# A change to a kernel

A Trainium2 kernel in raw Bass. Each change is traced through the code before it is run; then its result is given, and at the end why.

## The inputs

The reference program's inputs, by name, type and shape:

~~~text
x: float32 [16, 128, 256]
ctx_2048: float32 [16, 128, 256]
L0_xattn_Wq: float32 [512, 256]
L0_xattn_Wk: float32 [256, 64]
L0_xattn_Wv: float32 [256, 64]
L0_xattn_Wsk: float32 [256, 64]
L0_xattn_Wsv: float32 [256, 64]
L0_xattn_Wo: float32 [256, 256]
L0_ffn_w1: float32 [1024, 256]
L0_ffn_w2: float32 [256, 1024]
~~~

## The kernel

This version passes the check below. Parts that the changes do not touch are left out, as marked.

~~~python
from contextlib import ExitStack
import concourse.bass as bass
from concourse import mybir
F32 = mybir.dt.float32
BF16 = mybir.dt.bfloat16
U16 = mybir.dt.uint16
ALU = mybir.AluOpType
ACT = mybir.ActivationFunctionType
AX = mybir.AxisListType
P = 128
HID = 256
H = 32
HK = 8
G = H // HK
D = HID // H
BLK = 32
NI = P // BLK
# ... lines 18 to 21 left out
WIN = WIN_S + WIN_A
NB = 16
NPAIR = NB // 2
DFF = 1024
LN_EPS = 1e-5
Q_EPS = 1e-5
MAGIC = 1.5 * 2.0 ** 23
WINDOW = ((W_SSM, WIN_S + BLK), (BLK, WIN), (0, WIN), (0, WIN))
# ... lines 30 to 32 left out
DATA_ROWS = NCOMB * D
MASK_ROW = 64
SCORE_ROWS = 96
DH = D * HK
# ... lines 37 to 69 left out
    at = MASK_ROW - DATA_ROWS
# ... lines 71 to 78 left out
def xattn_ffn(nc, x_d, ctx_d, wq_d, wk_d, wv_d, wsk_d, wsv_d, wo_d, w1_d, w2_d, qc_d, kc_d, id_d, out_d, v_d):
    with ExitStack() as stack:
        def sb(name, shape, dt=F32):
            return stack.enter_context(nc.sbuf_tensor(name, shape, dt))
        def sem(name):
            return stack.enter_context(nc.semaphore(name))
        def sem2(name):
            return [sem(f"{name}_{i}") for i in range(2)]
        x_all = sb("x_all", [P, NB, HID])
        ctx_in = sb("ctx_in", [P, 2, 2, HID])
        xn = sb("xn", [P, 2, HID])
        act_t = sb("act_t", [P, 4, 2 * P])
# ... lines 91 to 98 stand in the diff
        q_split = sb("q_split", [DH, 3, 2 * NI, G, BLK], BF16)
        q_rest = sb("q_rest", [DH, 2 * NI, G, BLK])
        k_split = sb("k_split", [P, 3, 2, W_SSM + P], BF16)
        k_rest = sb("k_rest", [P, 2, P])
        k_win = sb("k_win", [DH, 3, 2, NI, WIN], BF16)
        q_aug = sb("q_aug", [P, 2, HK, 2, NI, G * BLK], BF16)
        k_aug = sb("k_aug", [P, 2, HK, 2, NI, WIN], BF16)
# ... lines 106 to 110 left out
        probs = sb("probs", [P, 2, 8, 512])
# ... lines 112 to 120 left out
        stats_x1 = sb("stats_x1", [P, NB, 6])
        x1_now = sb("x1_now", [P, HID])
        mv1 = sb("mv1", [P, NB, 2])
        mv2 = sb("mv2", [P, NB, 2])
        rstd1 = sb("rstd1", [P, NB])
        rstd2 = sb("rstd2", [P, NB])
# ... lines 127 to 133 stand in the diff
        bank_pv = psum[:, 4, :]
        bank_tr = psum[:, 5, :]
# ... lines 136 to 162 stand in the diff
        ctx_in_s, qk_moved, v_stored, v_staged, m_moved = map(sem2, ("ctx_loaded", "qk_moved", "v_stored", "v_staged", "m_moved"))
        (wo_zero, wq_ready, wk_ready, ident_ready, const_ready, v_zero, ln1_stats, ln1_rstd, xn_ready,
         act_t_done, act_t_out, q_proj, q_high, q_rest_s, q_parts, k_proj, k_high, k_rest_s, k_parts,
         v_proj, v_out, v_ready, s_done, s_max, nm_step, nm_ready, nm_t_done, nm_t_out, st_done, exp_done,
         pv_done, den_ready, o_ready, wo_done, x1_ready, ln2_stats, ln2_agg, q_mid, k_mid, bn_step, bn2_step, k_low, turn_done, quotient, x1_kept, ones_ready, rows_step) = (sem(n) for n in (
             "wo_zero", "wq_ready", "wk_ready", "ident_ready", "const_ready", "v_zero", "ln1_stats", "ln1_rstd", "xn_ready",
             "act_t_done", "act_t_out", "q_proj", "q_high", "q_rest_s", "q_parts", "k_proj", "k_high", "k_rest_s",
# ... lines 170 to 180 stand in the diff
            if not isinstance(value, int) or value > 0:
                eng.wait_ge(s, value)
        def token_tile(buf, n):
            if isinstance(n, int):
                return buf[:, n, :]
            return buf[:, bass.ds(n, 1), :].rearrange("p o f -> p (o f)")
        def column(buf, n):
            if isinstance(n, int):
                return buf[:, n:n + 1]
            return buf[:, bass.ds(n, 1)]
        def active(it, p, u):
# ... lines 192 to 195 left out
            return J < NPAIR, 0 <= s < NB, 0 <= s - 1 < NB, 0 <= s - 2 < NB
        def run(eng, body, first=1, last=4):
# ... lines 198 to 200 left out
            with eng.Fori(first, last) as it:
                body(it, 0)
                body(it, 1)
# ... lines 204 to 214 stand in the diff
            sp.dma_start(x_all[:, 0:2, :], x_d[0:2].rearrange("b t d -> t b d")).then_inc(x_first, 16)
            sp.dma_start(ctx_in[:, 0], ctx_d[0:2].rearrange("b t d -> t b d")).then_inc(ctx_in_s[0], 16)
            sp.dma_start(wkv_raw[:, 0:2, 0, :], wsk_d.rearrange("(k p) n -> p k n", p=P)).then_inc(wkv_in, 16)
            sp.dma_start(wkv_raw[:, 2:4, 0, :], wk_d.rearrange("(k p) n -> p k n", p=P)).then_inc(wkv_in, 16)
            sp.dma_start(wkv_raw[:, 0:2, 1, :], wsv_d.rearrange("(k p) n -> p k n", p=P)).then_inc(wkv_in, 16)
            sp.dma_start(wkv_raw[:, 2:4, 1, :], wv_d.rearrange("(k p) n -> p k n", p=P)).then_inc(wkv_in, 16)
            sp.dma_start(x_all[:, 2:NB, :], x_d[2:NB].rearrange("b t d -> t b d")).then_inc(x_rest, 16)
# ... lines 222 to 225 left out
            def tables(par, done):
                for b in range(2):
                    sp.dma_start(q_aug[DATA_ROWS:ALL_ROWS, par, :, b].rearrange("p h i q -> p h (i q)").bitcast(U16),
                                 qc_d).then_inc(done, 16)
                sp.dma_start(k_aug[DATA_ROWS:ALL_ROWS, par].rearrange("p h b i w -> p (h b) (i w)").bitcast(U16),
                             kc_d.unsqueeze(1).to_broadcast([CONST_ROWS, 2 * HK, NI * WIN])).then_inc(done, 16)
            tables(0, tab_in)
            def body(it, p):
                J = 2 * it + p
                if not (isinstance(J, int) and J + 1 >= NPAIR):
                    wait(sp, act_t_done, 2 * J)
# ... lines 237 to 242 stand in the diff
                    wait(sp, st_done, 8 * (2 * J - 2))
                    for r in range(NCOMB):
                        sp.dma_start(q_aug[D * r:D * r + D, p].rearrange("d h b i q -> d (h b i q)"),
                                     q_split[:, Q_PART[r]].rearrange("p n g q -> p (n g q)")).then_inc(qk_moved[p], 16)
                    wait(sp, k_parts, J + 1)
                    for r in range(NCOMB):
                        sp.dma_start(k_aug[D * r:D * r + D, p].rearrange("d h b i w -> d (h b i w)"),
# ... lines 250 to 256 left out
                    stage = v_stage[:].rearrange("p l b n -> p l (b n)")
                    for src in range(2):
                        sp.dma_start(stage[64 * src:64 * src + 64, 0:3, :],
                                     v_rows(p, src, [[V_ROW, 2 * BLK], [BLK * V_ROW, NI - 1], [1, V_ROW]])).then_inc(v_staged[p], 16)
                    for half in range(2):
                        part = stage[64 * half:64 * half + 64]
                        sp.dma_start(part[:, 3, :], v_d[p, :, 0:BLK, :]).then_inc(v_staged[p], 16)
# ... lines 264 to 275 stand in the diff
                    n = 2 * it + p
# ... lines 277 to 283 stand in the diff
                wait(pe, xn_ready, 2 * J + b + 1)
                wait(pe, ctx_in_s[p], 16 * (it + 1))
                wait(pe, act_t_out, 2 * J + b)
                wait(pe, nm_t_out, 2 * J - 2)
                for c in range(4):
                    src = ctx_in[:, p, b, :] if c < 2 else xn[:, b, :]
                    mm = pe.transpose(bank_tr[:, c * P:(c + 1) * P], src[:, (c % 2) * P:(c % 2 + 1) * P], ident[:])
                mm.then_inc(act_t_done, 1)
            def project_q(c, J):
# ... lines 293 to 295 left out
                for k in range(4):
                    mm = pe.matmul(bank_q[:, 256 * c:256 * c + 256], wq[:, k, c, :], act_t[:, k, :],
# ... lines 298 to 362 left out
            PIECES = [(0, 0, 1, 0), (0, 1, 2, 0), (0, 2, 3, 0), (0, 3, 1, 1), (1, 0, 2, 1), (1, 1, 3, 1),
                      (1, 2, 0, 2), (1, 3, 2, 3), (1, 3, 3, 4)]
            def values(n, par_v, par_p, b, t, J):
# ... lines 366 to 370 left out
                for c in range(4):
# ... lines 372 to 377 left out
                    mm = pe.matmul(out, sta, mov, start=(n == 0), stop=(n == len(PIECES) - 1), skip_group_check=True,
# ... lines 379 to 381 left out
            def project_out(t, J):
                wait(pe, o_ready, START + t + 1)
                wait(pe, q_rest_s, min(J + 1, NPAIR) if isinstance(J, int) else J + 1)
                wait(pe, x1_ready, START + t)
                for g in range(G):
                    mm = pe.matmul(bank_q[:, 0:HID], o_t[:, g, :], wo[:, g, :], start=(g == 0), stop=(g == G - 1))
                mm.then_inc(wo_done, 1)
            def body(it, p):
                J = 2 * it + p
                for u in range(2):
# ... lines 392 to 397 stand in the diff
                        if k < 8 and has_s:
                            scores(k, s, 1 - p, u)
                        if 1 <= k <= 3 and has_v:
                            for n in range(3 * k - 3, 3 * k):
                                values(n, p, u, u, pv, J)
                        if u == 0 and has_a:
# ... lines 404 to 409 left out
                        if u == 1 and has_a and k == 3:
                            project_v(J)
                        if k >= 4 and has_t:
# ... lines 413 to 455 stand in the diff
                            sta = xq_t[:, n, k, :]
                        else:
                            sta = xq_t[:, bass.ds(n, 1), k, :].rearrange("p o t -> p (o t)")
# ... lines 459 to 487 stand in the diff
            act.dma_start(wq_raw[:], wq_d.rearrange("(k p) n -> p k n", p=P)).then_inc(wq_in, 16)
            act.wait_ge(wo_zero, 1)
# ... lines 490 to 493 left out
            def body(it, p):
# ... lines 495 to 530 left out
                for u in range(2):
                    has_a, has_s, has_t, has_v = active(it, p, u)
                    s = 2 * J - 2 + u
                    for k in range(1, 12):
                        if u == 0 and has_a and k in (1, 2):
                            empty_transposes(k - 1)
                        if u == 0 and has_a and k == 4:
                            high_part_of_q()
                        if u == 0 and has_a and k == 5:
                            high_part_of_k()
                        if u == 1 and has_a and k == 3:
                            v_from_bank()
                        if has_t and k >= 4:
# ... lines 544 to 598 stand in the diff
                nc.gpsimd.tensor_scalar(dst[:, n0:n1], mv[:, n0:n1, 1], LN_EPS, None, ALU.add).then_inc(step, 1)
                pool.wait_ge(step, base)
                nc.gpsimd.tensor_tensor(dst[:, n0:n1], dst[:, n0:n1], neg_half[:, n0:n1], ALU.pow).then_inc(done, 1)
            pool.wait_ge(ln1_stats, 2)
            rstd(rstd1, mv1, 0, 2, bn_step, ln1_rstd, 1)
# ... lines 604 to 609 left out
            for e in range(2):
                for c in range(4):
                    nc.gpsimd.memset(mains[:, :, 2 * c + e, 16 + 8 * e:24 + 8 * e], 1.0)
                for left in range(3):
                    own = lefts[:, :, left, :, 16 + 8 * e:24 + 8 * e]
                    last = nc.gpsimd.tensor_scalar(own, own, 1.0, rows_of[:, left, e:e + 1], ALU.mult, ALU.add)
# ... lines 616 to 623 stand in the diff
                wait(pool, v_staged[K], 96 * (it + (p + 1) // 2))
                wait(pool, pv_done, START + 2 * J - 4)
                for e in range(2):
                    for i in range(3):
                        src = v_stage[:, i].rearrange("p b (c e d) -> p b c e d", c=4, e=2)[:, :, :, e, :]
                        dst = v_main[:, K, :, i].rearrange("p b (c e) m -> p b c e m", e=2)[:, :, :, e, 8 * e:8 * e + 8]
                        nc.gpsimd.tensor_tensor(dst, src, ones[:, 0:64].rearrange("p (b c d) -> p b c d", b=2, c=4), ALU.mult)
                    for left in range(3):
                        src = v_stage[:, 3 + min(left, 1)].rearrange("p b (c e d) -> p b c e d", c=4, e=2)[:, :, :, e, :]
                        last = nc.gpsimd.tensor_scalar(v_left[:, K, :, left, :, 8 * e:8 * e + 8], src,
                                                       rows_of[:, left, e:e + 1], None, ALU.mult)
                last.then_inc(v_ready, 1)
            def body(it, p):
                J = 2 * it + p
                if not isinstance(J, int) or J < NPAIR:
# ... lines 639 to 645 left out
                    nc.gpsimd.tensor_tensor(q_split[:, 2].rearrange("p n g q -> p (n g q)"), flat, mid,
                                            ALU.subtract).then_inc(q_parts, 1)
                    wait(pool, k_rest_s, J + 1)
                    wait(pool, k_parts, J)
                    nc.gpsimd.tensor_tensor(k_split[:, 1, 0, W_SSM:], k_rest[:, 0, :], ones[:], ALU.mult)
                    nc.gpsimd.tensor_scalar(k_split[:, 1, 1, W_SSM:], k_rest[:, 1, :], 1.0, None, ALU.mult).then_inc(k_mid, 1)
# ... lines 652 to 680 stand in the diff
                nc.vector.bn_stats(stats[:], x_all[:, n, :]).then_inc(nm_step, 1)
                dve.wait_ge(nm_step, 2 + n)
                nc.vector.bn_aggr(mv1[:, n, :], stats[:]).then_inc(ln1_stats, 1)
                dve.wait_ge(ln1_stats, n + 1)
# ... lines 685 to 777 left out
            def body(it, p):
                J = 2 * it + p
                for u in range(2):
                    has_a, has_s, has_t, has_v = active(it, p, u)
                    s = 2 * J - 2 + u
# ... lines 783 to 799 stand in the diff
                            rest_of_k(J)
                    if has_s:
# ... lines 802 to 881 stand in the diff
    import numpy as _np
    import concourse.bacc as _bacc
# ... lines 884 to 901 left out
~~~

## The check

Each version is built for the chip and then run in the instruction-level simulator with its race detector on. The run must end, and the outputs must be finite and agree with the reference within bounds. A version can fail by a data race, a semaphore race, a deadlock, NaN or inf, wrong values, a read of memory that it has not written, or a refusal by the build. The simulator fills memory that was never written with NaN and refuses most reads of bytes that still belong to an earlier tile.

## Change 1, to the kernel above

~~~diff
--- before.py
+++ after.py
@@ -91,8 +91,10 @@
         ident = sb("ident", [P, P])
         ident_b = sb("ident_b", [P, P], BF16)
         ones = sb("ones", [P, P])
-        wq_raw = sb("wq_raw", [P, 4, HID])
-        wq = sb("wq", [P, 4, 2, P])
+        magics = sb("magics", [P, 64])
+        wq_both = sb("wq_both", [P, 2, 4, HID])
+        wq_raw = wq_both[:, 0]
+        wq = wq_both[:, 1].rearrange("p k (c m) -> p k c m", c=2)
         wkv_raw = sb("wkv_raw", [P, 4, 2, HK * D])
         wk = sb("wk", [P, 4, HK * D])
         wo = sb("wo", [P, G, HID])
@@ -127,7 +129,10 @@
         small = sb("small", [P, 24])
         rows_of = sb("rows_of", [P, 3, 2])
         neg_half = sb("neg_half", [P, NB])
-        ffn_s = sb("ffn_s", [P, 4, NB])
+        nmr2 = sb("nmr2", [P, NB])
+        w1_t = sb("w1_t", [P, 2, DFF], BF16)
+        w2_t = sb("w2_t", [P, 8, HID], BF16)
+        ffn_s = sb("ffn_s", [P, 5, NB])
         psum = stack.enter_context(nc.psum_tensor("psum", [P, 8, 512], F32))
         bank_s = [psum[:, 0, :], psum[:, 1, :]]
         bank_t = [psum[:, 2, :], psum[:, 3, :]]
@@ -136,27 +141,23 @@
         bank_q = psum[:, 6, :]
         bank_k = psum[:, 7, :]
         bank_tr_b = bank_tr.bitcast(BF16)
-        k0 = k_aug[:, 0].rearrange("p a b c d -> p (a b c d)")
+        pr0 = probs[:, 0].rearrange("p a b -> p (a b)")
+        pr1 = probs[:, 1].rearrange("p a b -> p (a b)")
+        w1_raw = pr0[:, 0:2048]
+        w2_raw = pr0[:, 2048:4096]
+        w1_q = pr1[:, 0:1024].bitcast(BF16).rearrange("p (a d) -> p a d", a=8)
+        w2_q = pr1[:, 1024:2048].bitcast(BF16).rearrange("p (a f) -> p a f", a=2)
+        junk = pr1[:, 2048:4096]
+        xn2 = act_t
+        xq = xn[:].rearrange("p b d -> p (b d)").bitcast(BF16).rearrange("p (n d) -> p n d", n=4)
+        xq_t = wq_both[:].rearrange("p a k d -> p (a k d)").bitcast(BF16).rearrange("p (n k t) -> p n k t", n=NB, k=2)
+        q1 = q_aug[:, 1].rearrange("p a b c d -> p (a b c d)")
         k1 = k_aug[:, 1].rearrange("p a b c d -> p (a b c d)")
-        q0 = q_aug[:, 0].rearrange("p a b c d -> p (a b c d)")
-        q1 = q_aug[:, 1].rearrange("p a b c d -> p (a b c d)")
-        pr = probs[:].rearrange("p a b c -> p (a b c)")
-        w1_raw = k0[:, 0:4096].bitcast(F32)
-        w2_raw = k0[:, 4096:8192].bitcast(F32)
-        w1_t = k0[:, 8192:10240].rearrange("p (k f) -> p k f", k=2)
-        w2_t = pr[:, 7168:8192].bitcast(BF16).rearrange("p (f d) -> p f d", f=8)
-        w_tmp = q0[:, 0:4096].bitcast(F32)
-        w1_q = q0[:, 4096:6144].rearrange("p (a d) -> p a d", a=8)
-        w2_q = q0[:, 6144:8192].rearrange("p (a f) -> p a f", a=2)
-        xn2 = k1[:, 0:8192].bitcast(F32).rearrange("p (n d) -> p n d", n=NB)
-        xq = pr[:, 5120:7168].bitcast(BF16).rearrange("p (n d) -> p n d", n=NB)
         h_act = q1[:, 0:4096].bitcast(F32).rearrange("p (s f) -> p s f", s=2)
         h_rnd = q1[:, 4096:8192].bitcast(F32).rearrange("p (s f) -> p s f", s=2)
-        h_q = pr[:, 0:1024].bitcast(BF16).rearrange("p (s f) -> p s f", s=2)
-        h_t = pr[:, 1024:2048].bitcast(BF16).rearrange("p (s f t) -> p s f t", s=2, f=8)
-        xq_t = pr[:, 2048:4096].bitcast(BF16).rearrange("p (n k t) -> p n k t", n=NB, k=2)
-        y_out = pr[:, 4096:4608].rearrange("p (s d) -> p s d", s=2)
-        junk = pr[:, 0:2048]
+        h_q = k1[:, 0:2048].rearrange("p (s f) -> p s f", s=2)
+        h_t = k1[:, 2048:4096].rearrange("p (s f t) -> p s f t", s=2, f=8)
+        y_out = k1[:, 4096:5120].bitcast(F32).rearrange("p (s d) -> p s d", s=2)
         x_first, x_rest, id_in, tab_in, wq_in, wkv_in, wo_in = (sem(n) for n in (
             "x_first", "x_rest", "id_in", "tab_in", "wq_in", "wkv_in", "wo_in"))
         tab2_in, w12_in = sem("tab2_in"), sem("w12_in")
@@ -170,11 +171,14 @@
              "k_parts", "v_proj", "v_out", "v_ready", "s_done", "s_max", "nm_step", "nm_ready", "nm_t_done", "nm_t_out",
              "st_done", "exp_done", "pv_done", "den_ready", "o_ready", "wo_done", "x1_ready", "ln2_stats", "ln2_agg", "q_mid", "k_mid",
              "bn_step", "bn2_step", "k_low", "turn_done", "quotient", "x1_kept", "ones_ready", "rows_step"))
-        (w_sq, w_sum, w_rms, w_rms2, w_tmp_s, w_quant, w_trans, w_trans_out, ln2_rstd, ln2_step, xq_ready, xq_trans, xq_t_out,
-         h_done, h_gelu, h_max, h_scale_s, h_round, h_quant, h_trans, h_t_out, y_mm, y_ready) = (sem(n) for n in (
-             "w_sq", "w_sum", "w_rms", "w_rms2", "w_tmp_s", "w_quant", "w_trans", "w_trans_out", "ln2_rstd", "ln2_step",
-             "xq_ready", "xq_trans", "xq_t_out", "h_done", "h_gelu", "h_max", "h_scale_s", "h_round", "h_quant",
-             "h_trans", "h_t_out", "y_mm", "y_ready"))
+        (w_sq, w_sum, w_ms, w_rms, w_scale, w1_step, w2_step, w1_quant, w2_quant, w_trans, w_trans_out, ln2_step, ln2_factor,
+         xn2_ready, xq_step, xq_scale, xn2_round, xq_ready, xq_trans, xq_t_out,
+         h_done, h_gelu, h_max, h_floor, h_scale, h_round, h_quant, h_undo, h_trans, h_t_act, h_t_dve, y_mm, y_ready) = (
+             sem(n) for n in (
+                 "w_sq", "w_sum", "w_ms", "w_rms", "w_scale", "w1_step", "w2_step", "w1_quant", "w2_quant", "w_trans",
+                 "w_trans_out", "ln2_step", "ln2_factor", "xn2_ready", "xq_step", "xq_scale", "xn2_round", "xq_ready",
+                 "xq_trans", "xq_t_out", "h_done", "h_gelu", "h_max", "h_floor", "h_scale", "h_round", "h_quant",
+                 "h_undo", "h_trans", "h_t_act", "h_t_dve", "y_mm", "y_ready"))
         y_stored = sem2("y_stored")
         START = 1
         def wait(eng, s, value):
@@ -204,11 +208,31 @@
             for it in range(last, 5):
                 body(it, 0)
                 body(it, 1)
+        def run_ffn(step, extra, eng):
+            for i in range(4):
+                step(i // 2, i % 2)
+                extra(i)
+            with eng.Fori(2, NB // 2) as it:
+                step(it, 0)
+                step(it, 1)
+            for i in range(NB, NB + 3):
+                step(i // 2, i % 2)
+        def tile_of(it, p, lag):
+            n = 2 * it + p - lag
+            if isinstance(n, int) and not 0 <= n < NB:
+                return None
+            return n, (p + lag) % 2, it + (p - lag) // 2
         def q_out(gl, c):
             return bank_q[DH * gl:DH * gl + DH, 2 * P * c:2 * P * c + 2 * P].rearrange("p (n q) -> p n q", q=BLK)
         def key_windows(rows, first, blocks, width):
             a = rows[:, :, first:first + width]
             return bass.AP(tensor=a.tensor, offset=a.offset, ap=[a.ap[0], a.ap[1], [BLK, blocks], [1, width]])
+        def ternary(engine, eng, raw, which, dst, stepped, done):
+            engine.tensor_scalar(raw, raw, small[:, 4 + which:5 + which], MAGIC, ALU.mult, ALU.add).then_inc(stepped, 1)
+            eng.wait_ge(stepped, 1)
+            engine.tensor_scalar(raw, raw, MAGIC - 1.0, MAGIC + 1.0, ALU.max, ALU.min).then_inc(stepped, 1)
+            eng.wait_ge(stepped, 2)
+            engine.tensor_scalar(dst.rearrange("p a d -> p (a d)"), raw, MAGIC, None, ALU.subtract).then_inc(done, 1)
         block = stack.enter_context(nc.Block())
         @block.sync
         def _(sp):
@@ -237,6 +261,10 @@
                     sp.dma_start(ctx_in[:, 1 - p], ctx_d[bass.ds(2 * J + 2, 2)].rearrange("b t d -> t b d")).then_inc(
                         ctx_in_s[1 - p], 16)
                 if isinstance(J, int) and J == 0:
+                    sp.dma_start(w1_raw.rearrange("p (a d) -> p a d", a=8), w1_d.rearrange("(a p) d -> p a d", p=P)).then_inc(
+                        w12_in, 16)
+                    sp.dma_start(w2_raw.rearrange("p (a f) -> p a f", a=2), w2_d.rearrange("(a p) f -> p a f", p=P)).then_inc(
+                        w12_in, 16)
                     tables(1, tab2_in)
                 if not (isinstance(J, int) and J >= NPAIR):
                     wait(sp, q_parts, J + 1)
@@ -264,12 +292,6 @@
                         sp.dma_start(part[:, 4, :],
                                      v_d[p, 0:1, BLK * half:BLK * half + BLK, :].to_broadcast([2, BLK, V_ROW])).then_inc(
                                          v_staged[p], 16)
-                if isinstance(J, int) and J == NPAIR:
-                    sp.wait_ge(st_done, 8 * (NB - 2))
-                    sp.dma_start(w1_raw.rearrange("p (a d) -> p a d", a=8), w1_d.rearrange("(a p) d -> p a d", p=P)).then_inc(
-                        w12_in, 16)
-                    sp.dma_start(w2_raw.rearrange("p (a f) -> p a f", a=2), w2_d.rearrange("(a p) f -> p a f", p=P)).then_inc(
-                        w12_in, 16)
             run(sp, body, 1, 3)
             with sp.Fori(0, NB // 2) as it:
                 for p in range(2):
@@ -277,7 +299,7 @@
                     sp.wait_ge(y_ready, n + 1)
                     sp.dma_start(out_d[bass.ds(n, 1)].rearrange("o t d -> (o t) d"), y_out[:, p, :]).then_inc(y_stored[p], 16)
             for p in range(2):
-                sp.wait_ge(y_stored[p], 16 * (NB // 2))
+                sp.wait_ge(y_stored[p], 16 * (START + NB // 2))
         @block.tensor
         def _(pe):
             def transposes(b, it, p, J):
@@ -392,6 +414,9 @@
                     has_a, has_s, has_t, has_v = active(it, p, u)
                     s = 2 * J - 2 + u
                     t, pv = s - 1, s - 2
+                    at = (J, u) if isinstance(J, int) else None
+                    if at == (1, 1):
+                        transpose_weights()
                     if has_s and u == 0:
                         wait(pe, qk_moved[1 - p], 192 * (it + (p + 1) // 2))
                     for k in range(12):
@@ -413,43 +438,62 @@
                             if k == 4:
                                 wait(pe, m_moved[1 - u], 16 * (J if u == 1 else J - 1))
                             scores_t(k - 4, t, (1 - p) if u == 1 else p, 1 - u)
-                        if k == 8 and has_v:
+                        if at == (NPAIR, 1) and k == 4:
+                            transpose_xq(0)
+                        if at == (NPAIR + 1, 0) and k == 4:
+                            transpose_xq(1)
+                        if at == (NPAIR + 1, 1) and k == 4:
+                            transpose_xq(2)
+                        if k == 6 and has_v:
                             project_out(pv, J)
                     if has_s:
                         maxima(s, J)
+                    if at == (0, 0):
+                        pe.wait_ge(w_sq, 2)
+                        pe.matmul(bank_pv[:, 0:2], ones[:], small[:, 0:2], start=True, stop=True).then_inc(w_sum, 1)
+            def transpose_weights():
+                for m in range(4):
+                    if m < 2:
+                        pe.wait_ge(w2_quant, 1)
+                    else:
+                        pe.wait_ge(w1_quant, 1)
+                    wait(pe, w_trans_out, max(m - 2, 0))
+                    dst = psum[:, 2 + m % 3, :].bitcast(BF16)
+                    for a in range(8):
+                        src = w2_q[:, m, P * a:P * a + P] if m < 2 else w1_q[:, a, P * (m - 2):P * (m - 2) + P]
+                        mm = pe.transpose(dst[:, P * a:P * a + P], src, ident_b[:])
+                    mm.then_inc(w_trans, 1)
+                pe.wait_ge(w_trans_out, 4)
+            def transpose_xq(g):
+                pe.wait_ge(xq_ready, g + 1)
+                pe.wait_ge(v_out, NPAIR)
+                wait(pe, xq_t_out, g)
+                dst = bank_k.bitcast(BF16)
+                for a in range(8):
+                    mm = pe.transpose(dst[:, P * a:P * a + P], xq[:, a // 2, P * (a % 2):P * (a % 2) + P], ident_b[:])
+                mm.then_inc(xq_trans, 1)
             pe.wait_ge(id_in, 16)
             pe.wait_ge(ident_ready, 1)
             pe.wait_ge(wq_ready, 1)
             pe.wait_ge(wk_ready, 1)
-            pe.wait_ge(v_zero, 1)
             def body_guarded(it, p):
                 J = 2 * it + p
                 if isinstance(J, int) and J == 1:
                     pe.wait_ge(tab_in, 48)
                     pe.wait_ge(wo_in, 128)
+                    pe.wait_ge(v_zero, 1)
                 if isinstance(J, int) and J == 1:
                     pe.wait_ge(tab2_in, 48)
                 body(it, p)
             run(pe, body_guarded)
-            pe.wait_ge(w_sq, 2)
-            pe.matmul(bank_k[:, 0:2], ones[:], small[:, 0:2], start=True, stop=True).then_inc(w_sum, 1)
-            for m in range(4):
-                pe.wait_ge(w_quant, 1 if m < 2 else 2)
-                dst = psum[:, m, :].bitcast(BF16)
-                for a in range(8):
-                    src = w1_q[:, a, P * m:P * m + P] if m < 2 else w2_q[:, m - 2, P * a:P * a + P]
-                    mm = pe.transpose(dst[:, P * a:P * a + P], src, ident_b[:])
-                mm.then_inc(w_trans, 1)
-            for m in range(4):
-                pe.wait_ge(xq_ready, m // 2 + 1)
-                dst = psum[:, 4 + m, :].bitcast(BF16)
-                for a in range(8):
-                    mm = pe.transpose(dst[:, P * a:P * a + P], xq[:, 4 * m + a // 2, P * (a % 2):P * (a % 2) + P], ident_b[:])
-                mm.then_inc(xq_trans, 1)
-            pe.wait_ge(w_trans_out, 4)
-            pe.wait_ge(xq_t_out, 4)
+            pe.wait_ge(s_max, 8 * NB)
+            pe.wait_ge(exp_done, 8 * NB)
+            pe.wait_ge(o_ready, START + NB)
+            pe.wait_ge(x1_ready, START + NB)
+            pe.wait_ge(nm_t_out, NB)
             def up(n, slot):
                 wait(pe, h_gelu, n - 1)
+                wait(pe, xq_t_out, n // 4 + 1 if isinstance(n, int) else 4)
                 for half in range(2):
                     for k in range(2):
                         if isinstance(n, int):
@@ -459,29 +503,31 @@
                         mm = pe.matmul(psum[:, 2 * slot + half, :], sta, w1_t[:, k, 512 * half:512 * half + 512],
                                        start=(k == 0), stop=(k == 1))
                 mm.then_inc(h_done, 1)
-            def down(n, slot):
+            def turn(n, slot):
                 wait(pe, h_quant, n + 1)
-                wait(pe, h_t_out, n)
-                dst = psum[:, 4, :].bitcast(BF16)
+                wait(pe, h_t_act, n - 1)
+                wait(pe, h_t_dve, n - 1)
+                dst = psum[:, 4 + slot, :].bitcast(BF16)
                 for f in range(8):
                     mm = pe.transpose(dst[:, P * f:P * f + P], h_q[:, slot, P * f:P * f + P], ident_b[:])
                 mm.then_inc(h_trans, 1)
-                wait(pe, h_t_out, n + 1)
-                wait(pe, y_ready, n)
+            def down(n, slot):
+                wait(pe, h_t_act, n + 1)
+                wait(pe, h_t_dve, n + 1)
+                wait(pe, y_ready, n - 1)
                 for f in range(8):
-                    mm = pe.matmul(psum[:, 6, 0:HID], h_t[:, slot, f, :], w2_t[:, f, :], start=(f == 0), stop=(f == 7))
+                    mm = pe.matmul(psum[:, 6 + slot, 0:HID], h_t[:, slot, f, :], w2_t[:, f, :], start=(f == 0), stop=(f == 7))
                 mm.then_inc(y_mm, 1)
-            def tiles(it):
-                for p in range(2):
-                    down(2 * it + p, p)
-                    up(2 * it + p + 2, p)
-            up(0, 0)
-            up(1, 1)
-            tiles(0)
-            with pe.Fori(1, NB // 2 - 1) as it:
-                tiles(it)
-            down(NB - 2, 0)
-            down(NB - 1, 1)
+            def step(it, p):
+                for lag, stage in ((0, up), (2, turn), (3, down)):
+                    tile = tile_of(it, p, lag)
+                    if tile:
+                        stage(*tile[:2])
+            def extra(i):
+                if i == 3:
+                    transpose_xq(3)
+                    pe.wait_ge(xq_t_out, 4)
+            run_ffn(step, extra, pe)
         @block.scalar
         def _(act):
             act.dma_start(ident[:], id_d).then_inc(id_in, 16)
@@ -544,55 +590,89 @@
                             exponents(k - 4, s - 1, 1 - u)
                     if has_s:
                         max_rows(u, s)
+                    at = (J, u) if isinstance(J, int) else None
+                    if at == (0, 0):
+                        act.wait_ge(w12_in, 32)
+                        nc.scalar.activation(junk, w1_raw, ACT.Square, accum_out=small[:, 0:1]).then_inc(w_sq, 1)
+                        act.wait_ge(w_sq, 1)
+                        nc.scalar.activation(junk, w2_raw, ACT.Square, accum_out=small[:, 1:2]).then_inc(w_sq, 1)
+                    if at == (1, 0):
+                        weights_out()
+                    if at == (NPAIR, 0):
+                        normalise_x1(0)
+                        round_xn2(0)
+                    if at == (NPAIR, 1):
+                        xq_t_from_bank(0)
+                        normalise_x1(1)
+                        round_xn2(1)
+                    if at == (NPAIR + 1, 0):
+                        xq_t_from_bank(1)
+                        normalise_x1(2)
+                        round_xn2(2)
+                    if at == (NPAIR + 1, 1):
+                        xq_t_from_bank(2)
+            def weights_out():
+                for m in range(4):
+                    act.wait_ge(w_trans, m + 1)
+                    src = psum[:, 2 + m % 3, :].bitcast(BF16)
+                    if m < 2:
+                        dst, src = w2_t[:, :, P * m:P * m + P], src.rearrange("p (f d) -> p f d", f=8)
+                    else:
+                        dst = w1_t[:, m - 2, :]
+                    nc.scalar.activation(dst, src, ACT.Copy).then_inc(w_trans_out, 1)
+            def normalise_x1(g):
+                act.wait_ge(ln2_factor, 1 if g < 3 else 2)
+                act.wait_ge(x1_kept, 4 * g + 4)
+                act.wait_ge(v_proj, NPAIR)
+                wait(act, xq_ready, g)
+                for n in range(4 * g, 4 * g + 4):
+                    ins = nc.scalar.activation(xn2[:, n % 4, :], x_all[:, n, :], ACT.Identity, bias=nmr2[:, n:n + 1],
+                                               scale=rstd2[:, n:n + 1])
+                ins.then_inc(xn2_ready, 1)
+            def round_xn2(g):
+                act.wait_ge(xq_scale, g + 1)
+                for n in range(4 * g, 4 * g + 4):
+                    ins = nc.scalar.activation(xn2[:, n % 4, :], xn2[:, n % 4, :], ACT.Identity, bias=magic,
+                                               scale=ffn_s[:, 4, n:n + 1])
+                ins.then_inc(xn2_round, 1)
+            def xq_t_from_bank(g):
+                act.wait_ge(xq_trans, g + 1)
+                nc.scalar.activation(xq_t[:, 4 * g:4 * g + 4].rearrange("p n k t -> p (n k t)"), bank_k.bitcast(BF16),
+                                     ACT.Copy).then_inc(xq_t_out, 1)
+            magic = small[:, 20:21]
             run(act, body)
-            act.wait_ge(w12_in, 32)
-            act.wait_ge(pv_done, START + NB)
-            nc.scalar.activation(junk, w1_raw, ACT.Square, accum_out=small[:, 0:1]).then_inc(w_sq, 1)
-            act.wait_ge(w_sq, 1)
-            nc.scalar.activation(junk, w2_raw, ACT.Square, accum_out=small[:, 1:2]).then_inc(w_sq, 1)
-            act.wait_ge(w_sq, 2)
-            for m in range(4):
-                act.wait_ge(w_trans, m + 1)
-                dst = w1_t[:, m, :] if m < 2 else w2_t[:, :, P * (m - 2):P * (m - 2) + P]
-                src = psum[:, m, :].bitcast(BF16)
-                nc.scalar.activation(dst, src if m < 2 else src.rearrange("p (f d) -> p f d", f=8),
-                                     ACT.Copy).then_inc(w_trans_out, 1)
             def gelu(n, slot):
                 act.wait_ge(h_done, n + 1)
                 wait(act, h_round, n - 1)
                 nc.scalar.activation(h_act[:, slot, :], psum[:, 2 * slot:2 * slot + 2, :].rearrange("p a b -> p (a b)"),
                                      ACT.Gelu, scale=column(ffn_s[:, 1, :], n)).then_inc(h_gelu, 1)
-            def round_and_out(n, slot):
-                act.wait_ge(h_scale_s, n + 1)
-                act.wait_ge(h_gelu, n + 1)
+            def round_h(n, slot):
+                act.wait_ge(h_scale, n + 1)
                 wait(act, h_quant, n - 1)
-                nc.scalar.activation(h_rnd[:, slot, :], h_act[:, slot, :], ACT.Identity, bias=magic[:, 0:1],
+                nc.scalar.activation(h_rnd[:, slot, :], h_act[:, slot, :], ACT.Identity, bias=magic,
                                      scale=column(ffn_s[:, 2, :], n)).then_inc(h_round, 1)
             def transposed_out(n, slot):
                 act.wait_ge(h_trans, n + 1)
                 wait(act, y_mm, n - 1)
-                nc.scalar.activation(h_t[:, slot].rearrange("p f t -> p (f t)"), psum[:, 4, :].bitcast(BF16),
-                                     ACT.Copy).then_inc(h_t_out, 1)
-            magic = small[:, 20:21]
-            act.wait_ge(ln2_rstd, 2)
-            gelu(0, 0)
-            def tiles(it):
-                for p in range(2):
-                    n = 2 * it + p
-                    gelu(n + 1, 1 - p)
-                    round_and_out(n, p)
-                    transposed_out(n, p)
-            tiles(0)
-            with act.Fori(1, NB // 2 - 1) as it:
-                tiles(it)
-            gelu(NB - 1, 1)
-            round_and_out(NB - 2, 0)
-            transposed_out(NB - 2, 0)
-            round_and_out(NB - 1, 1)
-            transposed_out(NB - 1, 1)
+                nc.scalar.activation(h_t[:, slot, 0:4].rearrange("p f t -> p (f t)"),
+                                     psum[:, 4 + slot, 0:256].bitcast(BF16), ACT.Copy).then_inc(h_t_act, 1)
+            def step(it, p):
+                for lag, stage in ((0, gelu), (1, round_h), (2, transposed_out)):
+                    tile = tile_of(it, p, lag)
+                    if tile:
+                        stage(*tile[:2])
+            def extra(i):
+                if i == 0:
+                    normalise_x1(3)
+                if i == 1:
+                    round_xn2(3)
+                if i == 3:
+                    xq_t_from_bank(3)
+            run_ffn(step, extra, act)
         @block.gpsimd
         def _(pool):
             nc.gpsimd.memset(wo[:], 0.0).then_inc(wo_zero, 1)
+            nc.gpsimd.memset(magics[:], MAGIC)
             nc.gpsimd.memset(neg_half[:], -0.5).then_inc(const_ready, 1)
             pool.wait_ge(const_ready, 1)
             def rstd(dst, mv, n0, n1, step, done, base):
@@ -616,8 +696,6 @@
             last.then_inc(v_zero, 1)
             pool.wait_ge(v_zero, 1)
             pool.wait_ge(ones_ready, 1)
-            pool.wait_ge(ln1_stats, NB)
-            rstd(rstd1, mv1, 2, NB, bn_step, ln1_rstd, 2)
             def spread_v(it, p):
                 J = 2 * it + p
                 K = 1 - p
@@ -652,29 +730,47 @@
                     wait(pool, k_mid, J + 1)
                     nc.gpsimd.tensor_tensor(k_split[:, 2, :, W_SSM:], k_rest[:], k_split[:, 1, :, W_SSM:],
                                             ALU.subtract).then_inc(k_low, 1)
+                if isinstance(J, int) and J == 0:
+                    pool.wait_ge(ln1_stats, NB)
+                    rstd(rstd1, mv1, 2, NB, bn_step, ln1_rstd, 2)
+                    pool.wait_ge(w_ms, 1)
+                    nc.gpsimd.tensor_tensor(small[:, 4:6], small[:, 2:4], neg_half[:, 0:2], ALU.pow).then_inc(w_rms, 1)
+                    pool.wait_ge(w_rms, 1)
+                    ternary(nc.gpsimd, pool, w1_raw, 0, w1_q, w1_step, w1_quant)
+                if isinstance(J, int) and J == NPAIR:
+                    ln2_factors(0, 12, 1)
                 if not isinstance(J, int) or 1 <= J <= NPAIR:
                     spread_v(it, p)
+                if isinstance(J, int) and J == NPAIR + 1:
+                    ln2_factors(12, NB, 2)
+            def ln2_factors(n0, n1, done):
+                base = 4 * (done - 1)
+                cols = slice(n0, n1)
+                pool.wait_ge(ln2_agg, done)
+                rstd(rstd2, mv2, n0, n1, ln2_step, ln2_step, base + 1)
+                pool.wait_ge(ln2_step, base + 2)
+                nc.gpsimd.tensor_tensor(nmr2[:, cols], mv2[:, cols, 0], rstd2[:, cols], ALU.mult).then_inc(ln2_step, 1)
+                pool.wait_ge(ln2_step, base + 3)
+                nc.gpsimd.tensor_scalar(nmr2[:, cols], nmr2[:, cols], -1.0, None, ALU.mult).then_inc(ln2_step, 1)
+                pool.wait_ge(ln2_step, base + 4)
+                nc.gpsimd.tensor_scalar(nmr2[:, n0:n0 + 1], nmr2[:, n0:n0 + 1], 1.0, None, ALU.mult).then_inc(ln2_factor, 1)
             run(pool, body)
-            pool.wait_ge(ln2_agg, 1)
-            rstd(rstd2, mv2, 0, NB, bn_step, ln2_rstd, 3)
-            pool.wait_ge(w_rms, 1)
-            nc.gpsimd.tensor_tensor(small[:, 4:6], small[:, 2:4], neg_half[:, 0:2], ALU.pow).then_inc(w_rms2, 1)
-            pool.wait_ge(w_rms2, 1)
-            step = 0
-            for n, (raw, dst) in enumerate(((w1_raw, w1_q), (w2_raw, w2_q))):
-                if n:
-                    pool.wait_ge(w_quant, n)
-                nc.gpsimd.tensor_scalar(w_tmp, raw, small[:, 4 + n:5 + n], MAGIC, ALU.mult, ALU.add).then_inc(w_tmp_s, 1)
-                step += 1
-                pool.wait_ge(w_tmp_s, step)
-                nc.gpsimd.tensor_scalar(w_tmp, w_tmp, MAGIC - 1.0, MAGIC + 1.0, ALU.max, ALU.min).then_inc(w_tmp_s, 1)
-                step += 1
-                pool.wait_ge(w_tmp_s, step)
-                nc.gpsimd.tensor_scalar(dst.rearrange("p a d -> p (a d)"), w_tmp, MAGIC, None, ALU.subtract).then_inc(w_quant, 1)
+            def take_magic(n, slot):
+                wait(pool, h_round, n + 1)
+                wait(pool, h_trans, n - 1)
+                nc.gpsimd.tensor_tensor(h_q[:, slot, 0:64], h_rnd[:, slot, 0:64], magics[:], ALU.subtract)
+                nc.gpsimd.tensor_scalar(h_q[:, slot, 64:], h_rnd[:, slot, 64:], MAGIC, None, ALU.subtract).then_inc(h_quant, 1)
+            def step(it, p):
+                tile = tile_of(it, p, 1)
+                if tile:
+                    take_magic(*tile[:2])
+            run_ffn(step, lambda i: None, pool)
         @block.vector
         def _(dve):
             for n, s in enumerate((pv_done, o_ready, wo_done, x1_ready)):
                 nc.vector.memset(small[:, 20 + n:21 + n], MAGIC).then_inc(s, START)
+            for p in range(2):
+                nc.vector.memset(small[:, 8 + p:9 + p], 0.0).then_inc(y_stored[p], 16 * START)
             nc.vector.memset(ones[:], 1.0).then_inc(ones_ready, 1)
             nc.vector.memset(k_split[:], 0.0).then_inc(nm_step, 1)
             def ln1_stats_of(n):
@@ -783,17 +879,28 @@
                     if u == 0 and has_a:
                         normalise(0, J)
                         normalise(1, J)
-                    if isinstance(J, int) and J == 0 and u == 0:
-                        dve.wait_ge(x_rest, 16)
-                        for n in range(2, NB):
-                            ln1_stats_of(n)
+                    at = (J, u) if isinstance(J, int) else None
+                    if at == (NPAIR, 0):
+                        ln2_moments(0, 12)
+                    if at == (NPAIR, 1):
+                        floor_of(0)
+                    if at == (NPAIR + 1, 0):
+                        floor_of(1)
+                    if at == (NPAIR + 1, 1):
+                        floor_of(2)
                     for hk in range(8):
                         if has_s:
                             maximum(hk, s)
-                        if hk == 1 and u == 1 and has_a:
+                        if hk == 3 and u == 1 and has_a:
                             windows_of_k(it, p, J)
                         if hk == 3 and has_v:
                             divide(s - 2)
+                        if hk == 1 and at == (NPAIR, 1):
+                            xq_of(0)
+                        if hk == 4 and at == (NPAIR + 1, 0):
+                            xq_of(1)
+                        if hk == 4 and at == (NPAIR + 1, 1):
+                            xq_of(2)
                         if hk == 5 and u == 0 and has_a:
                             rest_of_q(J)
                         if hk == 7 and u == 0 and has_a:
@@ -802,80 +909,86 @@
                         split_maxima(s, 4 * s + NM0)
                     if has_v:
                         residual(s - 2)
+                    if at == (0, 0):
+                        dve.wait_ge(x_rest, 16)
+                        for n in range(2, NB):
+                            ln1_stats_of(n)
+                        dve.wait_ge(w_sum, 1)
+                        nc.vector.tensor_scalar(small[:, 2:4], bank_pv[:, 0:2], 1.0 / (DFF * HID), Q_EPS, ALU.mult,
+                                                ALU.max).then_inc(w_ms, 1)
+                    if at == (0, 1):
+                        dve.wait_ge(w_rms, 1)
+                        ternary(nc.vector, dve, w2_raw, 1, w2_q, w2_step, w2_quant)
+                        nc.vector.reciprocal(small[:, 6:8], small[:, 4:6]).then_inc(w_scale, 1)
+                    if at == (NPAIR + 1, 1):
+                        ln2_moments(12, NB)
+            def ln2_moments(n0, n1):
+                dve.wait_ge(ln2_stats, n1)
+                for n in range(n0, n1):
+                    last = nc.vector.bn_aggr(mv2[:, n, :], stats_x1[:, n, :])
+                last.then_inc(ln2_agg, 1)
+            def floor_of(g):
+                n = slice(4 * g, 4 * g + 4)
+                dve.wait_ge(xn2_ready, g + 1)
+                dve.wait_ge(w_scale, 1)
+                nc.vector.tensor_reduce(ffn_s[:, 0, n], xn2[:], AX.X, ALU.max, apply_absolute_value=True).then_inc(xq_step, 1)
+                dve.wait_ge(xq_step, 2 * g + 1)
+                nc.vector.tensor_scalar(ffn_s[:, 0, n], ffn_s[:, 0, n], Q_EPS, 1.0 / 127.0, ALU.max, ALU.mult).then_inc(
+                    xq_step, 1)
+                dve.wait_ge(xq_step, 2 * g + 2)
+                nc.vector.tensor_scalar(ffn_s[:, 1, n], ffn_s[:, 0, n], small[:, 6:7], None, ALU.mult)
+                nc.vector.reciprocal(ffn_s[:, 4, n], ffn_s[:, 0, n]).then_inc(xq_scale, 1)
+            def xq_of(g):
+                dve.wait_ge(xn2_round, g + 1)
+                wait(dve, xq_trans, g)
+                nc.vector.tensor_scalar(xq[:].rearrange("p n d -> p (n d)"), xn2[:].rearrange("p n d -> p (n d)"), MAGIC,
+                                        None, ALU.subtract).then_inc(xq_ready, 1)
             run(dve, body)
-            dve.wait_ge(ln2_stats, NB)
-            for n in range(NB):
-                last = nc.vector.bn_aggr(mv2[:, n, :], stats_x1[:, n, :])
-            last.then_inc(ln2_agg, 1)
-            dve.wait_ge(x1_kept, NB)
-            dve.wait_ge(w_sum, 1)
-            nc.vector.tensor_scalar(small[:, 2:4], bank_k[:, 0:2], 1.0 / (DFF * HID), Q_EPS, ALU.mult, ALU.max).then_inc(
-                w_rms, 1)
-            dve.wait_ge(ln2_rstd, 1)
-            dve.wait_ge(ln2_agg, 1)
-            step = 0
-            def chained(ins):
-                nonlocal step
-                step += 1
-                ins.then_inc(ln2_step, 1)
-                dve.wait_ge(ln2_step, step)
-            for half in range(2):
-                n = slice(8 * half, 8 * half + 8)
-                wide = [P, 8, HID]
-                mean, factor = mv2[:, n, 0:1].to_broadcast(wide), rstd2[:, n].unsqueeze(2).to_broadcast(wide)
-                chained(nc.vector.tensor_tensor(xn2[:, n, :], x_all[:, n, :], mean, ALU.subtract))
-                chained(nc.vector.tensor_tensor(xn2[:, n, :], xn2[:, n, :], factor, ALU.mult))
-                chained(nc.vector.tensor_reduce(ffn_s[:, 0, n], xn2[:, n, :], AX.X, ALU.max, apply_absolute_value=True))
-                chained(nc.vector.tensor_scalar(ffn_s[:, 0, n], ffn_s[:, 0, n], Q_EPS, None, ALU.max))
-                chained(nc.vector.reciprocal(ffn_s[:, 3, n], ffn_s[:, 0, n]))
-                chained(nc.vector.tensor_scalar(ffn_s[:, 3, n], ffn_s[:, 3, n], 127.0, None, ALU.mult))
-                chained(nc.vector.tensor_tensor(xn2[:, n, :], xn2[:, n, :], ffn_s[:, 3, n].unsqueeze(2).to_broadcast(wide),
-                                                ALU.mult))
-                nc.vector.tensor_scalar(xq[:, n, :], xn2[:, n, :], MAGIC, MAGIC, ALU.add, ALU.subtract).then_inc(xq_ready, 1)
-            dve.wait_ge(w_rms2, 1)
-            chained(nc.vector.reciprocal(small[:, 6:8], small[:, 4:6]))
-            chained(nc.vector.tensor_scalar(small[:, 16:18], small[:, 6:8], 1.0 / 127.0, None, ALU.mult))
-            nc.vector.tensor_scalar(ffn_s[:, 1, :], ffn_s[:, 0, :], small[:, 16:17], None, ALU.mult).then_inc(ln2_rstd, 1)
-            for m in range(4):
-                dve.wait_ge(xq_trans, m + 1)
-                nc.vector.tensor_copy(xq_t[:, 4 * m:4 * m + 4].rearrange("p n k t -> p (n k t)"),
-                                      psum[:, 4 + m, :].bitcast(BF16)).then_inc(xq_t_out, 1)
+            def largest(n, slot):
+                wait(dve, h_gelu, n + 1)
+                nc.vector.tensor_reduce(column(ffn_s[:, 0, :], n), h_act[:, slot, :], AX.X, ALU.max,
+                                        apply_absolute_value=True).then_inc(h_max, 1)
+            def transposed_out(n, slot):
+                wait(dve, h_trans, n + 1)
+                wait(dve, y_mm, n - 1)
+                nc.vector.tensor_copy(h_t[:, slot, 4:8].rearrange("p f t -> p (f t)"),
+                                      psum[:, 4 + slot, 256:512].bitcast(BF16)).then_inc(h_t_dve, 1)
             def scale_of(n, slot):
-                wait(dve, h_gelu, n + 1)
                 am = column(ffn_s[:, 0, :], n)
-                nc.vector.tensor_reduce(am, h_act[:, slot, :], AX.X, ALU.max, apply_absolute_value=True).then_inc(h_max, 1)
-                wait(dve, h_max, 4 * n + 1)
-                nc.vector.tensor_scalar(am, am, Q_EPS, None, ALU.max).then_inc(h_max, 1)
-                wait(dve, h_max, 4 * n + 2)
-                nc.vector.reciprocal(column(ffn_s[:, 2, :], n), am).then_inc(h_max, 1)
-                nc.vector.tensor_scalar(column(ffn_s[:, 3, :], n), am, small[:, 17:18], None, ALU.mult).then_inc(h_max, 1)
-                wait(dve, h_max, 4 * n + 4)
-                nc.vector.tensor_scalar(column(ffn_s[:, 2, :], n), column(ffn_s[:, 2, :], n), 127.0, None,
-                                        ALU.mult).then_inc(h_scale_s, 1)
-            def quantise(n, slot):
-                wait(dve, h_round, n + 1)
-                wait(dve, h_trans, n - 1)
-                nc.vector.tensor_scalar(h_q[:, slot, :], h_rnd[:, slot, :], MAGIC, None, ALU.subtract).then_inc(h_quant, 1)
-            def finish(n, slot, it):
+                wait(dve, h_max, n + 1)
+                nc.vector.tensor_scalar(am, am, Q_EPS, 1.0 / 127.0, ALU.max, ALU.mult).then_inc(h_floor, 1)
+                wait(dve, h_floor, n + 1)
+                nc.vector.reciprocal(column(ffn_s[:, 2, :], n), am).then_inc(h_scale, 1)
+            def finish(n, slot, earlier):
                 wait(dve, y_mm, n + 1)
-                wait(dve, h_max, 4 * n + 4)
-                wait(dve, y_stored[slot], 16 * it)
-                nc.vector.scalar_tensor_tensor(out=y_out[:, slot, :], in0=psum[:, 6, 0:HID], scalar=column(ffn_s[:, 3, :], n),
-                                               in1=token_tile(x_all, n), op0=ALU.mult, op1=ALU.add).then_inc(y_ready, 1)
-            scale_of(0, 0)
-            def tiles(it):
-                for p in range(2):
-                    n = 2 * it + p
-                    scale_of(n + 1, 1 - p)
-                    quantise(n, p)
-                    finish(n, p, it)
-            tiles(0)
-            with dve.Fori(1, NB // 2 - 1) as it:
-                tiles(it)
-            scale_of(NB - 1, 1)
-            for p in range(2):
-                quantise(NB - 2 + p, p)
-                finish(NB - 2 + p, p, NB // 2 - 1)
+                wait(dve, h_undo, n + 1)
+                wait(dve, y_stored[slot], 16 * (START + earlier))
+                nc.vector.scalar_tensor_tensor(out=y_out[:, slot, :], in0=psum[:, 6 + slot, 0:HID],
+                                               scalar=column(ffn_s[:, 3, :], n), in1=token_tile(x_all, n), op0=ALU.mult,
+                                               op1=ALU.add).then_inc(y_ready, 1)
+            def step(it, p):
+                tile = tile_of(it, p, 0)
+                if tile:
+                    largest(*tile[:2])
+                before = tile_of(it, p, 2)
+                if before:
+                    transposed_out(*before[:2])
+                if tile:
+                    scale_of(*tile[:2])
+                last = tile_of(it, p, 3)
+                if last:
+                    finish(*last)
+                if tile:
+                    undo_scale(*tile[:2])
+            def undo_scale(n, slot):
+                nc.vector.tensor_scalar(column(ffn_s[:, 3, :], n), column(ffn_s[:, 0, :], n), small[:, 7:8], None,
+                                        ALU.mult).then_inc(h_undo, 1)
+            def extra(i):
+                if i == 0:
+                    floor_of(3)
+                if i == 2:
+                    xq_of(3)
+            run_ffn(step, extra, dve)
 _INS = ["x", "ctx_2048", "L0_xattn_Wq", "L0_xattn_Wk", "L0_xattn_Wv", "L0_xattn_Wsk", "L0_xattn_Wsv", "L0_xattn_Wo",
         "L0_ffn_w1", "L0_ffn_w2"]
 def kernel(**inputs):
~~~

### Trace

1. The diff in order.
- Buffers: `magics`, `wq_both` (holding `wq_raw` and `wq`), `nmr2`, `w1_t`, `w2_t`, and a fifth row in `ffn_s`.
- Views: raw weights in `probs` slot 0; quantised weights and `junk` in slot 1; `xn2` on `act_t`; `xq` on `xn`; `xq_t` on `wq_both`; `h_*` and `y_out` on `q_aug`/`k_aug` slot 1.
- Semaphores: the FFN set is renamed and enlarged, and `y_stored` starts at 16.
- Helpers: `run_ffn`, `tile_of`, `ternary`.
- SP: the weight DMAs move to J == 0.
- PE: weight sum at (0,0), weight transposes at (1,1), `transpose_xq` near the end, `project_out` at k == 6, three-lag FFN.
- ACT, Pool, DVE: matching stages; x statistics and rstd move, and `windows_of_k` moves to hk == 3.

2. Sizes. `wq_both` is 2*4*256*4 = 8192 B, and `xq_t` needs 16*2*128*2 = 8192 B. `xq` is 4*256 bf16 in the 2048 B of `xn`. `act_t` is [P,4,256], as `xn2` uses it. Printed growth is 256+64+4096+4096+64 = 8576 B. The total rests on omitted allocations and cannot be formed.

3. Do attention probabilities overwrite the weights too early? The first exponents write slot 0 at (1,1) and slot 1 at (2,0). ACT runs `weights_out()` at the end of (1,0), waiting for `w_trans` 1 to 4. PE transposes after `w2_quant` and `w1_quant`, so by the fourth increment all raw and quantised reads are over. `junk` is columns 2048:4096 of slot 1, clear of `w1_q` and `w2_q`. Its second write waits for `w_sq` 1.

4. Is there a cycle at startup? ACT's added code at (0,0) waits for the SP loads and, before the second square, for its own `w_sq` 1. PE then sums after `w_sq` 2, and DVE produces `ln1_stats` 16 and `w_ms`. Pool J=0 produces rstd, `w_rms` and `w1_quant`. DVE (0,1) waits for `w_rms` and produces `w2_quant`. ACT at the end of (1,0) waits for PE at (1,1); PE needs nothing of `weights_out()` in (1,0), so PE can leave (1,0). No cycle appears.

5. Weight banks are 2, 3, 4, 2. For m=3 PE waits for `w_trans_out` 1, so bank 2 has been copied. `pe.wait_ge(w_trans_out, 4)` precedes later attention writes. The m<2 halves fill `w2_t`, and m=2,3 fill `w1_t[:, 0]` and `[:, 1]`. The block indices agree.

6. Pool LN2 counts. The first call makes `ln2_step` 1, waits 1, makes 2, waits 2, makes 3, waits 3, makes 4, waits 4. The second has base 4 and waits 5, 6, 7, 8. The factor is `-mean*rstd`, which with `scale=rstd2` gives the normalised x. `ln2_moments(0, 12)` at (8,0) follows residual 11 at (7,1).

7. Quantisation pipeline. `normalise_x1(0)` waits for `v_proj` 8, so PE has read the last `act_t` and `xn`. ACT then waits for `xq_scale` 1 from DVE at (8,1), which needs residual 12 from (8,0); PE's work there does not need ACT (8,1). `xq_of(0)` at hk 1 follows `xn2_round` 1. PE transposes at k 4 with `v_out` 8. ACT copies at the end of (8,1), then normalises group 1 after `xq_ready` 1. At (9,0) and (9,1), groups 1 and 2 take counts 2 and 3 the same way. Group 3 needs `ln2_factor` 2, from Pool J=9 after DVE's last residual; its later stages sit in extras 0 to 3.

8. FFN indices. At i=3, PE does up(3), turn(1), down(0), `transpose_xq(3)`. At it=2, p=0 it does up(4), turn(2), down(1). In the middle, it=4, p=1, n is 9, 7, 6 with slots 1, 1, 0. The tail i=16 to 18 finishes turns 14, 15 and downs 13, 14, 15. At it=2, p=0 DVE's `finish` has n=1, slot 1, earlier 0, waiting for 16. At p=1 it has n=2, earlier 1, waiting for 32. SP ends on 16*9=144, which is 16 plus eight stores.

9. Can the preset of `y_stored` be confused with a store? The memset raises it before DVE can raise `y_ready`, and each slot's next `y_ready` follows the wait for its last store. So 32 means preset plus one complete store. The Trainium skill's DMA page asks that a DMA semaphore be 0 at first DMA use; here it is 16. The counts stay unambiguous, but this departs from that advice. The looped `wait(pe, y_ready, n - 1)` has value 0 at n=1 and is simply already met.

10. Reuse inside the FFN. `gelu` n waits for `h_round` n-1, and that rounding followed `h_scale`, hence DVE's maximum of tile n-2. `h_rnd`, `h_q`, `h_t` and banks 4/5 are guarded by `h_quant`, `h_trans`, `y_mm` and both `h_t_act`/`h_t_dve`. Banks 6/7 wait for `y_ready` n-1, and bank 7's last `xq` transpose is read before down(1), through `xq_t_out` 4. The five waits after `run` cover the old readers of banks 0 to 6.

11. Do ACT and DVE meet in one bank? ACT reads `psum[:, 4 + slot, 0:256]` and DVE reads `256:512`, both after `h_trans` n+1, with nothing between them. The Trainium skill's PSUM page says that two engines in one bank and quadrant collide on the chip even when both read disjoint columns. This remains an open exposure. The accesses are reads of disjoint bytes, so no value depends on their order; whether the simulator's detector counts read against read is not stated.

12. Values. `ffn_s[0]` holds max/127, row 4 its reciprocal, row 1 that times `small[:, 6]`. The output takes h max/127 times `small[:, 7]`, set before `w_scale`. Both match the old factors. Pool's split of `h_q` covers 0:64 and 64:1024, and `magics` precedes the wait for `const_ready`.

13. Does `project_out` at k=6 stall? `o_ready` comes from `divide` at hk 3, and `rest_of_q` at hk 5 needs score 5, issued at k=5. Both can precede k=6.

14. Weighing: counts, views and stage order close on the printed lines. The riskiest new access is the shared read of banks 4/5 in step 11. Its byte ordering closes through `wait(pe, h_t_act, n - 1)` and `wait(pe, h_t_dve, n - 1)`, while the bank overlap itself stays a real doubt. The forecast is a pass, with an unordered bank access as the leading alternative.

Verdict before the run: it passes the check (chance of passing: 64 in 100).

### Result

The version failed with a data race.

~~~text
PsumBankConflict: PSUM bank conflict (core 0): Activation READ(psum) and the earlier DVE READ(psum) both use PSUM bank 4, partitions 0-31, and nothing orders them: the earlier instruction is DVE instruction #679 and engine Activation is only synchronized with DVE instructions through #676.
Prior Instruction I-3830 : DVE TensorCopy wait:S[h_trans]>=1 out=[dt.bfloat16@k_aug_set+12800:[[20480, 128], [1, 512]]] in=[dt.bfloat16@psum_set+4608:[[8192, 128], [1, 512]]]  update:S[h_t_dve]++1
Current Instruction I-2575 : ACT Activation wait:S[h_trans]>=1 out=[dt.bfloat16@k_aug_set+12288:[[20480, 128], [1, 512]]] in=[dt.bfloat16@psum_set+4096:[[8192, 128], [1, 512]], 0, 1, 0] func=ActivationFunctionType.Copy  update:S[h_t_act]++1
~~~

## Trying a fix

Step 11 found this: I-3830 (`out` at `h_t[:, slot, 4:8]`) and I-2575 (`h_t[:, slot, 0:4]`) both read bank 4 after `h_trans` 1, unordered. ACT must wait for `h_t_dve` n + 1; its copy ends its step, so it is the side to wait. No other printed pair shares a bank so.

~~~diff
--- before.py
+++ after.py
@@ -654,4 +654,5 @@
             def transposed_out(n, slot):
                 act.wait_ge(h_trans, n + 1)
+                act.wait_ge(h_t_dve, n + 1)
                 wait(act, y_mm, n - 1)
                 nc.scalar.activation(h_t[:, slot, 0:4].rearrange("p f t -> p (f t)"),
~~~

ACT now reads bank 4 or 5 only after DVE's copy of the same tile. The next write there already waits for both copies, so later pairs are ordered too. DVE's copy needs `h_gelu` of two tiles later, which ACT raises earlier in the same step, so no cycle appears. Later `h_t_dve` increments follow the counted ones on DVE. The remaining risk is a fault in the looped or final FFN stages that this stop hid. Chance of passing: 83 in 100.

The patched version passed the check.

The run confirms that the added wait satisfies the detector in all FFN stages and that nothing deadlocks; the patched version was not run on a chip. The wait cures the fault. It gives up the overlap of the two copies of one tile. "ACT must wait" is too strong: DVE's `transposed_out` could wait for `h_t_act` n + 1 instead, since ACT's copy needs nothing of DVE's same step.

## Why change 1 failed

The rule that decides, in the message and in the Trainium skill's PSUM page, is per bank and 32-partition quadrant: two engines collide there even when both read disjoint columns. Before the change, ACT alone read `psum[:, 4, :]` in the FFN tile loop.

A chip would be harmed if the reads overlap. The page measured read with read on ScalarE and VectorE: `PSUM_COLLISION`, status 1004 and mostly wrong data.

The trace in hindsight. Step 11 found the exact pair, quoted both slices and cited the right rule, then left it open because "no value depends on their order". The cited page contradicts that: colliding readers mostly get wrong data. The step treated byte overlap as the test for a race; the check lists only "a data race", and the result shows that its detector reports an unordered pair of reads by two engines in one PSUM bank and quadrant as one.

Step 14 named the bank overlap as a real doubt but still forecast a pass, leaning on byte ordering through `wait(pe, h_t_act, n - 1)` and `wait(pe, h_t_dve, n - 1)`. Those are PE waits before a later write to the bank and say nothing about ACT's copy against DVE's copy of the same tile. The printed code showed it: both copies wait for `h_trans` n + 1, and neither waits for the other.

Step 9's remark on the preset `y_stored` is a departure from the skill page's advice; the patched version keeps it. The arithmetic in steps 2 and 8 recounts correctly.

To carry over. When a change lets two of TensorE, ScalarE and VectorE access one PSUM bank, as by splitting its evacuation, check that waits order the accesses, reads as well as writes, or that they use different banks or quadrants. Disjoint columns and a shared producer semaphore do not separate them.
